# A change to a kernel

A Trainium2 kernel in raw Bass. Each change is traced through the code before it is run; then its result is given, and at the end why.

## The inputs

From the reference program:

~~~python
kernel_name = 'mk_xattn_seq_d1_seqx_r8_48d724'
~~~

The reference program's inputs, by name, type and shape:

~~~text
x: float32 [8, 256, 128]
ctx_768: float32 [8, 1601, 96]
L0_xattn_wq1: float32 [128, 1024]
L0_xattn_wk1: float32 [128, 1024]
L0_xattn_wv1: float32 [128, 1024]
L0_xattn_wo1: float32 [1024, 128]
L0_xattn_bo1: float32 [128]
L0_xattn_g1: float32 [128]
L0_xattn_b1: float32 [128]
L0_xattn_wq2: float32 [128, 1024]
L0_xattn_wk2: float32 [96, 1024]
L0_xattn_wv2: float32 [96, 1024]
L0_xattn_wo2: float32 [1024, 128]
L0_xattn_bo2: float32 [128]
L0_xattn_g2: float32 [128]
L0_xattn_b2: float32 [128]
L0_xattn_w_ff1: float32 [128, 1024]
L0_xattn_b_ff1: float32 [1024]
L0_xattn_w_ff2: float32 [512, 128]
L0_xattn_b_ff2: float32 [128]
L0_xattn_g3: float32 [128]
L0_xattn_b3: float32 [128]
~~~

## The kernel

This version passes the check below. Parts that the changes do not touch are left out, as marked.

~~~python
from contextlib import ExitStack
import concourse.bass as bass
from concourse import mybir
F32 = mybir.dt.float32
F32R = mybir.dt.float32r
ACT = mybir.ActivationFunctionType
ALU = mybir.AluOpType
AX = mybir.AxisListType
P = 128
AUG = 96
EPS = 1e-5
PAIR = 2
# ... lines 13 to 19 left out
        self.B, self.SQ, self.D = x.shape
# ... lines 21 to 30 left out
        self.FC = self.FF // P
# ... lines 32 to 58 left out
        self.b, self.bs, self.hp, self.np_ = b, bs, hp, np_
# ... lines 60 to 66 left out
def build(nc, x, ctx, w, out):
    sh = Shapes(x, ctx, w["wq1"], w["w_ff1"])
    B, SQ, D, H, NP_, QT, W, CT, DC = sh.B, sh.SQ, sh.D, sh.H, sh.NP, sh.QT, sh.W, sh.CT, sh.DC
    NSLAB, HC, FC, HD = sh.NSLAB, sh.HC, sh.FC, sh.HD
# ... lines 71 to 77 left out
    CROSS = Stage("cross", CT, [P] * CT, sh.CLAST, DC + 1, DC, 2, 4, 16,
                  [t % NSB for t in range(CT)] + [(t + 1) % NSB for t in range(CT)])
    STAGES = (SELF, CROSS)
    with ExitStack() as stack:
# ... lines 82 to 86 left out
        xs = sb("xs", [P, NSLAB, D])
# ... lines 88 to 98 left out
        mt = sb("mt", [P, 4, P])
        bo = sb("bo", [P, 3, D])
        bff1 = sb("bff1", [P, 2 * FC])
        raw = sb("raw", [P, 3, HD])
# ... lines 103 to 122 left out
        q_hi = sb("q_hi", [P, 4, W], F32R)
# ... lines 124 to 134 left out
        w1 = sb("w1", [P, 2, 2 * sh.FF], F32R)
        w1_hi, w1_lo = w1[:, 0], w1[:, 1]
# ... lines 137 to 142 left out
        dk_hi = flat(raw[:, 1:3]).bitcast(F32R)
        dk_lo = flat(w1[:])
        banks = [stack.enter_context(nc.psum_tensor(f"bank{i}", [P, 512], F32)) for i in range(8)]
        s_ps = banks[0:3]
        u_ps = banks[3]
        mx_ps = banks[4:6]
        o_ps = banks[6]
        m_ps = banks[7]
        mx_banks = {SELF: mx_ps[0:1], CROSS: mx_ps}
        FIRST_MX = (mx_ps[0], m_ps)
        FIRST_Q = (mx_ps[1], u_ps, o_ps, mx_ps[1])
        q_bank = {SELF: mx_ps[1], CROSS: m_ps}
        z_bank = {SELF: mx_ps[1], CROSS: m_ps}
        prep_ps = mx_ps[1]
        B_PS = (o_ps, m_ps, o_ps, m_ps)
# ... lines 158 to 161 left out
        wo_in, ff_in, mt_made, mt_step, bias_added = (
            sem(n) for n in ("wo_in", "ff_in", "mt_made", "mt_step", "bias_added"))
# ... lines 164 to 167 left out
        wr_ready, wr_done, wk_done, diff_done, d_ready, dhi_done, dlo_done, kap_ready, kap_done, qr_ready, qr_done = (
            sem(n) for n in ("wr_ready", "wr_done", "wk_done", "diff_done", "d_ready", "dhi_done", "dlo_done",
                             "kap_ready", "kap_done", "qr_ready", "qr_done"))
# ... lines 171 to 173 left out
        wff_ready, wff_hi, wff_lo = sem("wff_ready"), sem("wff_hi"), sem("wff_lo")
        LN = ("var_ready", "rstd_made", "stat_step", "row_step", "z_made", "zt_ready")
        S = {}
        for st in STAGES:
            S[st.name] = {n: sem(f"{st.name}_{n}") for n in (
                "scores_ready", "exp_done", "plo_done", "pv_done", "q_ready", "qhi_done", "qlo_done",
                "mx_ready", "mx_read", "quarter_ready", "negm_ready", "u_copied", "out_ready", "rden_made",
                "out_read", "half_added", "pair_added", "batch_added", "zhi_done", "zlo_done", "chi_done", "vhi_done",
                "vlo_done", "prow_in", "ctx_ready") + LN}
        for st in STAGES:
            S[st.name]["mrow_in"] = [sem(f"{st.name}_mrow_in{k}") for k in range(st.nq)]
        FFN = {n: sem(f"ff_{n}") for n in LN}
# ... lines 186 to 191 stand in the diff
                    body(Pair(b, b, hp, NP_), b == B - 1)
        def ahead_pairs(st):
            return [Pair(0, 0, n, NP_) for n in range(st.ahead)]
        def tile_ahead(st, pr, t, n, last):
            nxt = pr.next((t + n) // st.nt, last)
            return (nxt, (t + n) % st.nt) if nxt else None
        def first_tiles(st, n):
            return [(Pair(0, 0, i // st.nt, NP_), i % st.nt) for i in range(n)]
        def needs_prep(st, pr, last):
            return not last and pr.hp + st.ahead + 1 == NP_
        def mx_count(st, pr):
            return pr.g * st.mx_groups
        C0 = Pair(0, 0, 0, NP_)
        B_ORDER = (0, 2, 1, 3)
        A_ORDER = (0, 2, 1, 3)
        SELF_PREP = {(0, 0): ("wt", 0), (0, 1): ("wt", 1), (0, 2): ("wt", 2), (0, 4): ("wt", 3), (0, 5): ("a", 0),
# ... lines 208 to 211 left out
                     (B - 1, 3): ("cz", None)}
# ... lines 213 to 217 left out
        def caught_up(hp, t):
            n = sum(sum(c) for c in CATCH_UP[:hp]) + sum(CATCH_UP[hp][:t])
            out = []
            for i in range(n, n + CATCH_UP[hp][t]):
                pr = C0.next(1 + i // 16, False)
                out.append(("mx", (pr, range(i % 16, i % 16 + 1))))
            return out
        def start(st):
            if st is CROSS:
                return [("q", (C0.next(1, False), prep_ps))]
            p = [Pair(0, 0, n, NP_) for n in range(4)]
# ... lines 229 to 231 left out
        def plan(st, pr, last):
            steps = [[] for _ in range(st.nt)]
            nxt = pr.next(st.ahead, last)
            prep = needs_prep(st, pr, last)
            first = isinstance(pr.b, int) and pr.b == 0
            if st is SELF:
                before = pr.next(st.ahead - 1, last)
# ... lines 239 to 242 left out
                if first and pr.hp == 0:
                    steps[0] += [("b", 0), ("b", 1)]
                    steps[1].append(("wt1", 5))
                if first and pr.hp == 1:
                    steps[0] += [("b", 2), ("b", 3)]
                steps[0].append(("scale", 2))
                if nxt:
                    steps[1].append(("mx", (nxt, range(0, 1))))
                if prep:
                    steps[1].append(("z", None))
                if (pr.b, pr.hp) in SELF_PREP:
                    steps[1].append(SELF_PREP[pr.b, pr.hp])
                if last:
                    if pr.hp == 4:
                        steps[0].append(("cq", (C0, prep_ps)))
                    if pr.hp == 5:
                        steps[1].append(("qr", (C0, o_ps)))
                    for t in range(st.nt):
                        if (pr.hp, t) in C0_SHARES:
                            steps[t].append(("cmx", (C0, C0_SHARES[pr.hp, t])))
                steps[1].append(("out", None))
                return steps, nxt
            n0, n1 = 1, CT
            catching = first and pr.hp < len(CATCH_UP)
            if catching:
                for k in range(CT):
                    steps[k] += caught_up(pr.hp, k)
            if nxt:
                steps[6 if catching and pr.hp == 0 else 0].append(("q", (nxt, q_bank[st])))
                if not catching:
                    for k in range(n0, n1):
                        steps[k].append(("mx", (nxt, share(k - n0, n1 - n0))))
            steps[2].append(("out", None))
            steps[3].append(("scale", 1))
            if first:
                for k in range(CT):
                    if (pr.hp, k) in CROSS_FIRST:
                        steps[k].append(CROSS_FIRST[pr.hp, k])
            after = pr.next(1, last)
            if after:
                for k in range(4):
                    steps[(1 if pr.g == 0 else 5) + k].append(("kap", (after, k)))
            if pr.g == 0:
                steps[5].append(("qr", (after, m_ps)))
            if nxt:
                steps[10].append(("qr", (nxt, m_ps)))
            if prep:
                steps[4].append(("z", None))
                for k in range(4):
                    steps[5 + 2 * k].append(("prep", k))
# ... lines 293 to 298 stand in the diff
        CGROUPS = [range(0, 4), range(4, 8), range(8, 12), range(12, CT)]
        DGROUPS = [range(0, 3), range(3, 7), range(7, 10), range(10, CT)]
        KAP_IN = [slice(0, 7 * P), slice(7 * P, SKP)]
        KAP_DMAS, D_DMAS = 4, 2
        def dcols(n):
            return slice(DGROUPS[n][0] * P, (DGROUPS[n][-1] + 1) * P)
        def dwidth(n):
            return len(DGROUPS[n]) * P
        def m_row(pr):
            return slice(pr.hp % 2 * W, pr.hp % 2 * W + W)
# ... lines 309 to 318 left out
        WT_PS = (s_ps[0], s_ps[1], s_ps[2], s_ps[0], u_ps, o_ps)
        A_PS = (m_ps, mx_ps[0], o_ps, mx_ps[1])
        def bank_view(bank, c, rows=P):
            return bank[0:rows, 0:4 * c].rearrange("p (h c) -> p h c", h=4)
        def a_heads(t, i, c):
            k = A_ORDER[i]
            return heads(t, k % 2, k // 2, c)
        def b_bank(n):
            return B_PS[n] if n < 4 else o_ps
# ... lines 328 to 334 stand in the diff
        def ffx(c):
            t = wt[:, 0:2].rearrange("p a c d -> p (a c d)") if c % 2 == 0 else raw[:, 1:3].rearrange("p a c -> p (a c)")
            return t
        block = stack.enter_context(nc.Block())
        def load_context(sp, b):
            full = (CT - 1) * P
# ... lines 341 to 345 left out
        def load_end(sp, b, kp):
            sp.wait_ge(S["cross"]["vlo_done"], (b + 1) * len(SPLITS))
            high, low, end = (t.bitcast(F32) for t in (cn_hi[:, kp, CT - 1, :], cn_lo[:, kp, CT - 1, :], cn_end[:, kp, :]))
            sp.dma_start(end[0:sh.CLAST], high[0:sh.CLAST]).then_inc(end_in, 16)
            sp.dma_start(end[sh.CLAST:sh.CLAST + LEFT], low[TWICE:sh.CLAST]).then_inc(end_in, 16)
            sp.dma_start(high[sh.CLAST:P], low[sh.CLAST:P]).then_inc(end_in, 16)
        def mrows(sp, st):
            s = S[st.name]
            def row(pr):
# ... lines 355 to 359 left out
                for j in range(4):
                    if st is CROSS and isinstance(pr.g, int) and pr.g == 0:
                        sp.wait_ge(s["quarter_ready"], j + 1)
                    if st is SELF:
                        dst = q_hi[AUG:AUG + 1, q, j * P:(j + 1) * P]
# ... lines 365 to 367 left out
            def kap_rows(pr, n):
                sp.wait_ge(kap_done, 4 * pr.g + 2 * n + 2)
# ... lines 370 to 374 left out
            def d_rows(b, n):
                sp.wait_ge(dhi_done, 4 * b + n + 1)
                if b > 0:
                    sp.wait_ge(s["scores_ready"], (b * NP_ - 1) * CT + DGROUPS[n][-1] + 1)
# ... lines 379 to 381 left out
            def body(pr, last):
# ... lines 383 to 409 left out
            if st is CROSS:
                load_end(sp, 0, 0)
                sp.wait_ge(S["self"]["q_ready"], B * NP_)
# ... lines 413 to 418 left out
            if st is SELF:
                sp.wait_ge(w_ready, 6)
                sp.dma_start(raw[0:DC, 2, :], w["wv2"]).then_inc(w_in[2], 16)
                sp.wait_ge(b_made, 4)
                sp.dma_start(wo[:], w["wo2"].rearrange("(c p) d -> p c d", p=P)).then_inc(wo_in, 16)
            else:
                sp.wait_ge(wr_ready, 2)
                sp.dma_start(raw[:, 0, :], w["w_ff1"]).then_inc(ff_in, 16)
                sp.dma_start(w2[:], w["w_ff2"].rearrange("(c p) d -> p c d", p=P)).then_inc(ff_in, 16)
            pairs(sp, st, body)
        @block.sync
        def _(sp):
            for i, n in enumerate(("wq1", "wk1", "wv1")):
                sp.dma_start(raw[:, i, :], w[n]).then_inc(w_in[i], 16)
            sp.dma_start(wo[:], w["wo1"].rearrange("(c p) d -> p c d", p=P)).then_inc(wo_in, 16)
            sp.dma_start(xs[:, QT:], x[1:B].rearrange("b (t p) d -> p (b t) d", p=P)).then_inc(x_in, 16)
            load_context(sp, 0)
            for i, n in enumerate(("wq2", "wk2")):
                sp.wait_ge(w_ready, 2 * i + 2)
                sp.dma_start(raw[0:w[n].shape[0], i, :], w[n]).then_inc(w_in[i], 16)
# ... lines 439 to 445 left out
        def split_context(pool, b, kp, n):
            s, tiles = S["cross"], slice(SPLITS[n][0], SPLITS[n][-1] + 1)
# ... lines 448 to 454 left out
            nc.gpsimd.tensor_tensor(out=cn_lo[:, kp, tiles, 0:DC], in0=craw[:, tiles, :],
                                    in1=cn_hi[:, kp, tiles, 0:DC].bitcast(F32), op=ALU.subtract).then_inc(s["vlo_done"], 1)
        def difference_context(pool, b):
            pool.wait_ge(S["cross"]["ctx_ready"], 4 * (b + 1))
            pool.wait_ge(S["cross"]["vlo_done"], (b + 1) * len(SPLITS))
            for n, (t0, t1) in enumerate(((10, CT), (7, 10), (4, 7), (3, 4))):
                if n:
                    pool.wait_ge(diff_done, 4 * b + n)
                nc.gpsimd.tensor_tensor(out=craw[:, t0:t1, :], in0=craw[:, t0:t1, :], in1=craw[:, t0 - 3:t1 - 3, :],
                                        op=ALU.subtract).then_inc(diff_done, 1)
        @block.gpsimd
        def _(pool):
            g = nc.gpsimd
            def power(s, c, k, n):
                pool.wait_ge(s["var_ready"], c + 1)
                g.tensor_tensor(out=rstd[:, k, 0:n], in0=veps[:, k, 0:n], in1=mhalf[:, 0:n],
                                op=ALU.pow).then_inc(s["rstd_made"], 1)
            def add_pairs(st):
                s = S[st.name]
                def body(pr, last):
# ... lines 475 to 478 left out
                    if st is CROSS and not last and 1 <= pr.hp <= 5:
                        pool.wait_ge(s["pv_done"], pr.b * (NP_ * CT))
                        for n in (pr.hp - 1,) if pr.hp < 5 else (4, 5):
                            split_context(pool, pr.b + 1, (pr.bs + 1) % 2, n)
                        if pr.hp == 5:
                            difference_context(pool, pr.b + 1)
                    if not last and pr.hp == 0:
# ... lines 486 to 494 stand in the diff
                            pool.wait_ge(s["batch_added"], pr.b)
                        elif st is CROSS:
                            pool.wait_ge(S["self"]["batch_added"], B)
                        n = STAGES.index(st)
                        before = bo[:, n:n + 1, :].to_broadcast([P, QT, D])
# ... lines 500 to 526 left out
            power(S["self"], 0, 0, QT)
            pool.wait_ge(bias_in, 64)
            add_pairs(SELF)
            pool.wait_ge(S["self"]["pair_added"], B * NP_)
# ... lines 531 to 533 left out
            for c in range(4):
                if c == 2:
                    power(FFN, 3, 1, 4)
                pool.wait_ge(FFN["z_made"], c + 1 if c < 2 else 4)
# ... lines 538 to 541 left out
        def _(act):
            def copy(dst, src):
                return nc.scalar.activation(dst, src, ACT.Copy)
            def context_group(n, b, kp, bank):
                s = S["cross"]
                act.wait_ge(s["ctx_ready"], b * 4 + n + 1)
                cols = slice(CGROUPS[n][0] * P, CGROUPS[n][0] * P + width(n))
                copy(ct_hi[0:DC, kp, cols], bank[0:DC, 0:width(n)]).then_inc(s["chi_done"], 1)
            def wt_copy(i):
                if by_act(i):
                    m, k = i // 2, i % 2
                    act.wait_ge(w_ready, i + 1)
                    copy(wt[:, m, 4 * k:4 * k + 4, :], bank_view(WT_PS[i], P)).then_inc(w_act, 1)
            def a_high(i):
                act.wait_ge(a_ready, i + 1)
                copy(a_heads(a_hi, i, P), bank_view(A_PS[i], P)).then_inc(a_hi_done, 1)
            def d_high(n, b, bank):
# ... lines 559 to 561 left out
                copy(dk_hi[0:DC, dcols(n)], bank[0:DC, 0:dwidth(n)]).then_inc(dhi_done, 1)
            def kap_copy(pr, n, bank):
                act.wait_ge(kap_ready, 4 * pr.g + n + 1)
                copy(kap[:, dcols(n)], bank[:, 0:dwidth(n)]).then_inc(kap_done, 1)
# ... lines 566 to 570 left out
            def b_copy(n):
                if n >= 4:
                    act.wait_ge(b_made, n + 1)
                    act.wait_ge(bm_set, 3)
                    copy(b_heads(n), bank_view(b_bank(n), D, DC)).then_inc(b_copied, 1)
            def scale_out(s, g):
                act.wait_ge(s["rden_made"], g + 1)
                act.wait_ge(s["pair_added"], count(g))
                for hh, bank in enumerate((o_ps, m_ps)):
                    for j in range(QT):
                        i = nc.scalar.activation(o_sb[:, hh, j, :], bank[:, j * (D + 2):j * (D + 2) + D], ACT.Copy,
                                                 scale=rden[:, QT * hh + j:QT * hh + j + 1])
                i.then_inc(s["out_read"], 1)
            def z_parts(st, b, kp, bank):
                s = S[st.name]
                act.wait_ge(s["zt_ready"], b + 1)
# ... lines 587 to 590 left out
            def queries(st, pr, bank):
                s = S[st.name]
                act.wait_ge(s["q_ready"], pr.g + 1)
                copy(q_hi[:, pr.hp % st.nq, :], bank[:]).then_inc(s["qhi_done"], 1)
            def attention(st):
                s = S[st.name]
                def u_copy(g, k):
                    act.wait_ge(s["pv_done"], (g + 1) * st.nt)
                    act.wait_ge(s["out_ready"], count(g - 1))
                    copy(u_sb[0:st.drows, k, :], u_ps[0:st.drows, :]).then_inc(s["u_copied"], 1)
# ... lines 601 to 607 left out
                def body(pr, last):
                    steps, nxt = plan(st, pr, last)
                    for t in range(st.nt):
# ... lines 611 to 615 left out
                        for what, arg in steps[t]:
# ... lines 617 to 630 left out
                            if what == "dprep":
                                d_high(arg, pr.b + 1, o_ps)
                            if what == "kap" and st is SELF:
                                kap_copy(C0, arg, prep_ps)
                            if what == "kap" and st is CROSS:
                                kap_copy(*arg, m_ps)
# ... lines 637 to 642 left out
                            if what == "scale" and not (isinstance(pr.g, int) and pr.g < arg):
                                scale_out(s, pr.g - arg)
# ... lines 645 to 653 left out
                if st is CROSS:
                    scale_out(S["self"], B * NP_ - 1)
                pairs(act, st, body)
                u_copy(B * NP_ - 1, (NP_ - 1) % 2)
                if st is SELF:
                    scale_out(s, B * NP_ - 2)
# ... lines 660 to 667 left out
            for i in range(4):
                wt_copy(i)
            z_parts(SELF, 0, 0, prep_ps)
            for i in range(2):
                a_high(i)
            attention(SELF)
# ... lines 674 to 693 stand in the diff
                                         bias=bff1[:, FC + f:FC + f + 1]).then_inc(gelu_done, 1)
        @block.vector
        def _(dve):
            v = nc.vector
            def d_low(n, b, bank):
                dve.wait_ge(dhi_done, b * 4 + n + 1)
                v.tensor_tensor(out=dk_lo[0:DC, dcols(n)], in0=bank[0:DC, 0:dwidth(n)],
                                in1=dk_hi[0:DC, dcols(n)].bitcast(F32), op=ALU.subtract).then_inc(dlo_done, 1)
# ... lines 702 to 706 left out
            def wk_copy():
                dve.wait_ge(w_in[1], 32)
                v.tensor_copy(wk_r[:], raw[0:DC, 1, :]).then_inc(wk_done, 1)
# ... lines 710 to 714 left out
            def a_low(i):
                dve.wait_ge(a_hi_done, i + 1)
                v.tensor_tensor(out=a_heads(a_lo, i, P), in0=bank_view(A_PS[i], P),
                                in1=a_heads(a_hi, i, P).bitcast(F32), op=ALU.subtract).then_inc(a_lo_done, 1)
# ... lines 719 to 723 left out
            def a2_parts(i):
                k = A_ORDER[i]
                high, src = heads(a2_hi, k % 2, k // 2, DC), bank_view(prep_ps, DC)
                dve.wait_ge(a2_ready, i + 1)
                v.tensor_copy(high, src).then_inc(a2_hi_done, 1)
                dve.wait_ge(a2_hi_done, i + 1)
                v.tensor_tensor(out=heads(a2_lo, k % 2, k // 2, DC), in0=src, in1=high.bitcast(F32),
                                op=ALU.subtract).then_inc(a2_lo_done, 1)
# ... lines 732 to 736 left out
            def make_mt(parts):
                dve.wait_ge(consts, 3)
                for k, i in parts:
                    dve.wait_ge(gb_in[i], 32)
                    v.tensor_scalar(mt[:, k, :], fold[:], gcol[:, i:i + 1], None, ALU.mult).then_inc(mt_step, 1)
# ... lines 742 to 751 left out
            def ln_stats(s, tiles, c, k):
                ln_sums(s, tiles, k, range(len(tiles)))
                ln_variances(s, tiles, c, k)
            def ln_sums(s, tiles, k, part):
                for i in part:
                    v.bn_stats(stats[:, k, i, :], tiles[i]).then_inc(s["stat_step"], 1)
            def ln_variances(s, tiles, c, k):
                n = len(tiles)
                dve.wait_ge(s["stat_step"], c * (2 * n) + n)
                v.tensor_copy(veps[:, k, 0:1], stats[:, k, 0, 0:1])
                for i in range(n):
                    v.bn_aggr(mv[:, k, i, :], stats[:, k, i, :]).then_inc(s["stat_step"], 1)
                dve.wait_ge(s["stat_step"], c * (2 * n) + 2 * n)
                v.tensor_scalar(veps[:, k, 0:n], mv[:, k, 0:n, 1], EPS, None, ALU.add).then_inc(s["var_ready"], 1)
            def ln_rows(s, tiles, c, k, part=None):
                n = len(tiles)
                part = range(n) if part is None else part
                if part[0] == 0:
                    dve.wait_ge(s["rstd_made"], c + 1)
                for i in part:
                    v.tensor_scalar(z[:, k, i, :], tiles[i], mv[:, k, i, 0:1], rstd[:, k, i:i + 1],
                                    ALU.subtract, ALU.mult).then_inc(s["row_step"], 1)
                if part[-1] == n - 1:
                    dve.wait_ge(s["row_step"], c * n + n)
                    v.memset(z[:, k, 0:n, AUG:AUG + 1], 1.0).then_inc(s["z_made"], 1)
            def z_parts(st, b, kp, bank):
                s = S[st.name]
                dve.wait_ge(s["zhi_done"], b + 1)
                i = v.tensor_tensor(out=zt_lo[:, kp, :], in0=bank[:, 0:SQ],
                                    in1=zt_hi[:, kp, :].bitcast(F32), op=ALU.subtract)
                if st is SELF:
                    i = v.tensor_tensor(out=zn_lo[:, kp, :, :], in0=z[:, kp, 0:QT, :],
                                        in1=zn_hi[:, kp, :, :].bitcast(F32), op=ALU.subtract)
                i.then_inc(s["zlo_done"], 1)
            def denominators(st, g):
                s = S[st.name]
                dve.wait_ge(s["out_ready"], g + 1)
                for hh, bank in enumerate((o_ps, m_ps)):
                    den = bank[:, 0:QT * (D + 2)].rearrange("p (j c) -> p j c", j=QT)[:, :, D:D + 1]
                    i = v.reciprocal(rden[:, QT * hh:QT * hh + QT].rearrange("p (j o) -> p j o", o=1), den)
                i.then_inc(s["rden_made"], 1)
            def add_batch(st, b):
                s = S[st.name]
                dve.wait_ge(s["pair_added"], (b + 1) * NP_)
                rows = xs[:, bass.ds(b * QT, QT), :]
                v.tensor_tensor(out=rows, in0=o_sum[:], in1=rows, op=ALU.add).then_inc(s["batch_added"], 1)
            def next_norm(st, hp, t):
                if st is SELF and (hp, t) == (1, 1):
# ... lines 800 to 816 stand in the diff
                v.tensor_tensor(out=q_lo[0:st.qrows, k, :], in0=bank[0:st.qrows, :],
                                in1=q_hi[0:st.qrows, k, :].bitcast(F32), op=ALU.subtract).then_inc(s["qlo_done"], 1)
            def maxima(st, pr, groups, mx=None):
                s, k = S[st.name], pr.hp % st.nq
                mx = mx or mx_banks[st]
                for n in groups:
# ... lines 823 to 840 left out
            def attention(st):
                s = S[st.name]
                def low_part(pr, t):
                    k, kr = st.slot(pr.hp, t), st.lrows[t]
                    dve.wait_ge(s["exp_done"], pr.g * st.nt + t + 1)
                    v.tensor_tensor(out=p_lo[0:kr, k, :], in0=p_32[0:kr, k, :], in1=p_hi[0:kr, k, :].bitcast(F32),
                                    op=ALU.subtract).then_inc(s["plo_done"], 1)
                def body(pr, last):
                    steps, nxt = plan(st, pr, last)
                    for t in range(st.nt):
                        ahead = tile_ahead(st, pr, t, LEAD_DVE, last)
                        if ahead:
                            low_part(*ahead)
                        for what, arg in steps[t]:
                            if what == "z":
                                z_parts(st, pr.b + 1, (pr.bs + 1) % 2, z_bank[st])
                            if what == "dprep":
                                d_low(arg, pr.b + 1, o_ps)
# ... lines 859 to 871 left out
                                a2_parts(arg)
                            if what == "b":
                                b_copy(arg)
                            if what == "cz":
                                z_parts(CROSS, 0, 0, prep_ps)
                            if what == "cq":
# ... lines 878 to 883 stand in the diff
                            add_batch(st, pr.b - 1)
                        if st is SELF and (pr.b, pr.hp, t) == (1, 6, 1):
                            wk_copy()
                        if st is CROSS and isinstance(pr.g, int) and pr.g == 0 and t == 8:
                            add_batch(SELF, B - 1)
                        if t == 1 and pr.hp == 1 and not last:
                            if st is SELF and isinstance(pr.b, int) and pr.b == 0:
                                dve.wait_ge(x_in, 16)
                            if st is CROSS and isinstance(pr.b, int):
                                dve.wait_ge(S["self"]["batch_added"], B)
                            ln_stats(s, row_tiles(pr.b + 1), pr.b + 1, (pr.bs + 1) % 2)
                        if t == 1 and pr.hp == 2 and not last:
                            ln_rows(s, row_tiles(pr.b + 1), pr.b + 1, (pr.bs + 1) % 2)
                        if last:
# ... lines 898 to 909 left out
                for pr, t in first_tiles(st, LEAD_DVE):
                    low_part(pr, t)
                if st is CROSS:
                    denominators(SELF, B * NP_ - 1)
                pairs(dve, st, body)
# ... lines 915 to 939 stand in the diff
                ff_add(1)
                gated(3)
                ff_add(2)
                ff_add(3)
            def low(c):
                dve.wait_ge(ffz_hi, c + 1)
                v.tensor_tensor(out=q_lo[:, c, :], in0=t_ps[c][:], in1=q_hi[:, c, :].bitcast(F32),
                                op=ALU.subtract).then_inc(ffz_lo, 1)
            def gated(c, between=()):
                dve.wait_ge(ff2_ready, count(c - 1))
                for f in range(FC):
                    dve.wait_ge(gelu_done, FC * c + f + 1)
                    dve.wait_ge(ff1_ready, 2 * (FC * c + f) + 2)
                    v.scalar_tensor_tensor(out=ffx(c)[:, f * 512:(f + 1) * 512], in0=lin_ps[f % 2][:],
                                           scalar=bff1[:, f:f + 1], in1=p_32[:, f % 2, :],
                                           op0=ALU.add, op1=ALU.mult).then_inc(act_done, 1)
                    if f < len(between):
                        between[f]()
# ... lines 958 to 965 left out
            ln_stats(S["self"], row_tiles(0), 0, 0)
            wt_copy(0)
            ln_rows(S["self"], row_tiles(0), 0, 0)
# ... lines 969 to 977 left out
        def _(pe):
            mm = nc.tensor.matmul
            def three(dst, k_hi, k_lo, m_hi, m_lo, first=True, last=True):
                mm(dst, k_hi, m_hi, start=first, stop=False)
                mm(dst, k_hi, m_lo, start=False, stop=False)
                return mm(dst, k_lo, m_hi, start=False, stop=last)
            def context_group(n, b, kp, bank):
                s = S["cross"]
# ... lines 986 to 1001 left out
            def kap_fill(pr, n, bank):
# ... lines 1003 to 1006 left out
                if pr.g == 1 and n == 0:
                    pe.wait_ge(S["self"]["out_read"], B * NP_)
                if pr.g > 1 and n == 0:
                    pe.wait_ge(S["cross"]["out_read"], pr.g - 1)
                    if pr.hp == NP_ - 2 and pr.b < B - 1:
                        pe.wait_ge(S["cross"]["zlo_done"], pr.b + 2)
                pe.wait_ge(kap_done, 4 * pr.g + n)
                mm(bank[:, 0:dwidth(n)], wk_r[:, pr.hp * P:(pr.hp + 1) * P], dk_lo[0:DC, dcols(n)],
                   start=True, stop=True).then_inc(kap_ready, 1)
            def query_rest(pr, bank):
                if pr.g == 0:
                    pe.wait_ge(S["self"]["out_read"], B * NP_ - 4)
                else:
                    pe.wait_ge(kap_done, 4 * max(pr.g, 2))
                    if pr.g >= 2:
                        pe.wait_ge(S["cross"]["qlo_done"], pr.g + 1)
# ... lines 1023 to 1028 stand in the diff
                m, k = i // 2, i % 2
                if k == 0:
                    pe.wait_ge(w_in[m], 16)
                if i == 3:
                    pe.wait_ge(w_dve, 1)
                if i == 4:
# ... lines 1035 to 1037 left out
                for j in range(4):
                    ins = mm(bank_view(WT_PS[i], P)[:, j, :], raw[:, m, (4 * k + j) * P:(4 * k + j + 1) * P],
                             mt[:, (0, 1, 0)[m], :], start=True, stop=True)
                ins.then_inc(w_ready, 1)
            def a_fill(i):
# ... lines 1043 to 1051 left out
                r = slice(64 * odd, 64 * odd + 64)
                for j in range(4):
                    c = 4 * half + j
                    ins = mm(bank_view(A_PS[i], P)[:, j, :], wt[r, 0, c, :], wt[r, 1, c, :], start=True, stop=True)
# ... lines 1056 to 1058 left out
            def prep_copied(pr):
                before = (pr.b, pr.hp - 1) if pr.hp else (pr.b - 1, NP_ - 1)
# ... lines 1061 to 1065 left out
                if what == "ctx":
                    pe.wait_ge(S["cross"]["chi_done"], i + 1)
# ... lines 1068 to 1071 left out
                if what == "kap":
                    pe.wait_ge(kap_done, i + 1)
# ... lines 1074 to 1085 left out
            def a2_fill(i):
# ... lines 1087 to 1090 left out
                r = slice(64 * odd, 64 * odd + 64)
                for j in range(4):
                    c = 4 * half + j
                    ins = mm(bank_view(prep_ps, DC)[:, j, :], wt[r, 0, c, :], wt[r, 1, c, 0:DC],
                             start=True, stop=True)
                ins.then_inc(a2_ready, 1)
            def b_fill(n):
                k, rows = B_ORDER[n % 4], P if n < 4 else DC
# ... lines 1099 to 1108 left out
                if n == 4:
                    pe.wait_ge(wo_in, 32)
                    pe.wait_ge(wt2_dve, 6)
                    pe.wait_ge(S["self"]["out_read"], B * NP_)
# ... lines 1113 to 1115 left out
                r = slice(64 * odd, 64 * odd + 64)
                for j in range(4):
                    c = 4 * half + j
                    ins = mm(bank_view(b_bank(n), D, rows)[:, j, :], wt[r, 2, c, 0:rows], wo[r, c, :],
                             start=True, stop=True)
                ins.then_inc(b_made, 1)
            def z_transposed(st, b, kp, n_queries, n_out, bank):
# ... lines 1123 to 1125 left out
                if st is CROSS:
                    pe.wait_ge(s["out_read"], n_out)
                for j in range(QT):
                    ins = nc.tensor.transpose(bank[:, j * P:(j + 1) * P], z[:, kp, j, :], ident[:])
                ins.then_inc(s["zt_ready"], 1)
            def outputs(st, g, hp, n_queries):
                s = S[st.name]
                pe.wait_ge(s["u_copied"], g + 1)
                pe.wait_ge(s["out_read"], count(g))
                if st is CROSS:
# ... lines 1136 to 1141 stand in the diff
                    h = hp * PAIR + hh
                    for j in range(QT):
                        c = hh * SQ + j * P
                        ins = mm(bank[:, j * (D + 2):(j + 1) * (D + 2)], u_sb[0:st.drows, hp % 2, c:c + P], bm[0:st.drows, h, :],
                                 start=True, stop=True)
                ins.then_inc(s["out_ready"], 1)
            def queries(st, pr, bank, n_back=None):
# ... lines 1149 to 1152 left out
                if st is CROSS:
                    pe.wait_ge(s["out_read"], count(pr.g - st.ahead - 1))
                    if pr.g >= 2:
                        pe.wait_ge(kap_done, 4 * max(pr.g - 1, 2))
                        pe.wait_ge(qr_done, pr.g)
                ah_all, al_all = (a_hi, a_lo) if st is SELF else (a2_hi, a2_lo)
                for hh in range(PAIR):
# ... lines 1160 to 1162 left out
                    mm(dst, ah_all[:, h, :], zh, start=True, stop=False)
                    mm(dst[0:st.qrows], al_all[:, h, 0:st.qrows], zh, start=False, stop=False)
                    ins = mm(dst, ah_all[:, h, :], zl, start=False, stop=True)
                ins.then_inc(s["q_ready"], 1)
            def maxima(st, pr, groups, mx=None):
                s, kp, k = S[st.name], pr.bs % 2, pr.hp % st.nq
                mx = mx or mx_banks[st]
                for n in groups:
# ... lines 1171 to 1175 left out
                    if st is SELF:
                        for j in range(QT):
                            c = (QT * n + j) * P
                            ins = mm(mx[n % len(mx)][:, j * SQ:(j + 1) * SQ], q_hi[:, k, c:c + P], zt_hi[:, kp, :],
                                     start=True, stop=True)
                    else:
                        c, x0, xw = n // 4 * P, MX0[n % 4], MXW[n % 4]
                        ins = mm(mx[n % len(mx)][:, 0:xw], q_hi[0:DC, k, c:c + P], ct_hi[0:DC, kp, x0:x0 + xw],
                                 start=True, stop=True)
                    ins.then_inc(s["mx_ready"], 1)
            def attention(st):
                s = S[st.name]
                def scores(pr, t):
# ... lines 1189 to 1197 left out
                    if st is SELF:
                        mm(dst[:], zt_hi[:, kp, c], q_hi[:, k, :], start=True, stop=False)
                        mm(dst[:], zt_hi[:, kp, c], q_lo[:, k, :], start=False, stop=False)
                        mm(dst[:], zt_lo[:, kp, c], q_hi[:, k, :], start=False, stop=True).then_inc(s["scores_ready"], 1)
# ... lines 1202 to 1212 left out
                    for part, q in enumerate((q_hi, q_lo)):
                        for hh in range(PAIR):
                            h = slice(hh * SQ, hh * SQ + SQ)
                            ins = mm(dst[:, h], x_stat[2 * hh + part][:, c], q[:, k, h], start=False, stop=(part, hh) == (1, 1),
                                     skip_group_check=t >= NSB)
                    ins.then_inc(s["scores_ready"], 1)
                def values(pr, t):
                    kp, k, kr = pr.bs % 2, st.slot(pr.hp, t), st.krows[t]
                    dst = u_ps[0:st.drows, :]
# ... lines 1222 to 1226 left out
                    if st is CROSS and t == CT - 1:
                        if pr.hp == 0:
                            pe.wait_ge(end_in, 48 * (pr.b + 1))
                        mm(dst, cn_hi[:, kp, t, 0:DC + 1], p_hi[:, k, :], start=False, stop=False)
# ... lines 1231 to 1233 left out
                        mm(dst, cn_end[0:n, kp, 0:DC + 1], p_lo[0:n, k, :], start=False, stop=True).then_inc(s["pv_done"], 1)
# ... lines 1235 to 1239 left out
                    mm(dst, vh, p_hi[0:kr, k, :], start=t == 0, stop=False)
                    mm(dst, vl, p_hi[0:kr, k, :], start=False, stop=False)
                    pe.wait_ge(s["plo_done"], pr.g * st.nt + t + 1)
                    mm(dst, vh, p_lo[0:kr, k, :], start=False, stop=t == st.nt - 1).then_inc(s["pv_done"], 1)
                def body(pr, last):
                    steps, nxt = plan(st, pr, last)
                    for t in range(st.nt):
                        ahead = tile_ahead(st, pr, t, LEAD_PE, last)
# ... lines 1248 to 1250 left out
                        for what, arg in steps[t]:
                            if what == "z":
                                z_transposed(st, pr.b + 1, (pr.bs + 1) % 2, nxt.g + 1, pr.g, z_bank[st])
                            if what == "prep":
                                if arg == 0:
                                    pe.wait_ge(s["out_read"], pr.g)
                                context_group(arg, pr.b + 1, (pr.bs + 1) % 2, o_ps)
                            if what == "dprep":
                                if arg == 0:
                                    pe.wait_ge(s["out_read"], pr.g)
# ... lines 1261 to 1266 stand in the diff
                                if st is SELF:
                                    prep_copied(pr)
                                    if isinstance(pr.g, int) and pr.g == 0:
                                        pe.wait_ge(a_lo_done, 4)
                                queries(st, *arg)
                            if what == "mx":
# ... lines 1273 to 1275 left out
                            if what == "cmx":
                                if arg[1][0] == 0:
                                    pe.wait_ge(s["mx_read"], B * NP_ * st.mx_groups)
                                    pe.wait_ge(S["cross"]["qlo_done"], 1)
# ... lines 1280 to 1284 left out
                            if what in ("wt", "a", "ctx", "wr", "d", "kap", "cz") and st is SELF:
                                after.append((what, arg))
                            if what == "out" and not (isinstance(pr.g, int) and pr.g == 0):
                                args = (pr.g - 1, (pr.hp - 1) % NP_, nxt.g + 1 if nxt else B * NP_)
                                if st is SELF:
                                    after.append(("out", args))
                                else:
                                    if isinstance(pr.g, int) and pr.g == 1:
                                        pe.wait_ge(b_copied, 8)
                                    if pr.hp == NP_ - st.ahead and not last:
                                        pe.wait_ge(s["chi_done"], 4 * (pr.b + 2))
                                    if pr.hp == NP_ - 1 and not last:
# ... lines 1297 to 1322 left out
                else:
                    pe.wait_ge(S["self"]["exp_done"], B * NP_ * QT)
# ... lines 1325 to 1335 left out
                    if what == "a1":
                        a_fill(arg)
                for pr, t in first_tiles(st, LEAD_PE):
                    scores(pr, t)
                if st is CROSS:
                    outputs(SELF, B * NP_ - 1, NP_ - 1, B * NP_)
# ... lines 1342 to 1357 stand in the diff
                first(2)
                transposed(3)
                second(1)
                first(3)
                second(2)
# ... lines 1363 to 1376 stand in the diff
                              q_lo[:, c, :]).then_inc(ff1_ready, 1)
            def second(c):
                pe.wait_ge(act_done, FC * (c + 1))
                pe.wait_ge(ff_added, count(c - 1))
                for j in range(4):
                    for f in range(FC):
                        ins = mm(ff2_ps[c % 2][:, j * D:(j + 1) * D], ffx(c)[:, f * 512 + j * P:f * 512 + (j + 1) * P],
                                 w2[:, f, :], start=f == 0, stop=f == FC - 1)
# ... lines 1385 to 1411 left out
~~~

## The check

Each version is built for the chip and then run in the instruction-level simulator with its race detector on. The run must end, and the outputs must be finite and agree with the reference within bounds. A version can fail by a data race, a semaphore race, a deadlock, NaN or inf, wrong values, a read of memory that it has not written, or a refusal by the build. The simulator fills memory that was never written with NaN and refuses most reads of bytes that still belong to an earlier tile.

## Change 1, to the kernel above

~~~diff
--- before.py
+++ after.py
@@ -186,6 +186,14 @@
         ff1_ready, gelu_done, act_done, ff2_ready, ff_added = (
             sem(n) for n in ("ff1_ready", "gelu_done", "act_done", "ff2_ready", "ff_added"))
         ffz_hi, ffz_lo = sem("ffz_hi"), sem("ffz_lo")
+        FFN_POWER = (2, 3, 6)
+        FFN_NORM = {(0, 6): ("sums", 0, (0, 1)), (0, 9): ("sums", 0, (2, 3)), (1, 6): ("var", 0, ()),
+                    (1, 8): ("sums", 1, (0, 1)), (1, 10): ("sums", 1, (2, 3)), (2, 6): ("var", 1, ()),
+                    (3, 4): ("rows", 0, (0,)), (3, 6): ("rows", 0, (1,)), (3, 8): ("rows", 0, (2,)),
+                    (3, 10): ("rows", 0, (3,)), (4, 4): ("rows", 1, (0,)), (4, 6): ("rows", 1, (1,)),
+                    (4, 8): ("rows", 1, (2,)), (4, 10): ("rows", 1, (3,)), (5, 4): ("sums", 2, (0, 1)),
+                    (5, 6): ("sums", 2, (2, 3)), (5, 8): ("var", 2, ()), (7, 9): ("rows", 2, (0, 1)),
+                    (7, 11): ("rows", 2, (2, 3))}
         def pairs(eng, st, body):
             for b in range(B):
                 for hp in range(NP_):
@@ -293,6 +301,12 @@
             if pr.hp + st.ahead == NP_ and not last:
                 for k in range(4):
                     steps[6 + 2 * k].append(("dprep", k))
+            if last and pr.hp == NP_ - 2:
+                steps[10].append(("w1", 0))
+                steps[12].append(("w1", 1))
+            if last and pr.hp == NP_ - 1:
+                steps[5].append(("ffz", 0))
+                steps[8].append(("ffz", 1))
             return steps, nxt
         def share(k, n):
             return range(16 * k // n, 16 * (k + 1) // n)
@@ -328,7 +342,7 @@
         def b_heads(n):
             k = B_ORDER[n % 4]
             return heads(bm, k % 2, k // 2, D)[0:P if n < 4 else DC]
-        t_ps = [s_ps[2], u_ps, o_ps, m_ps]
+        t_ps = [m_ps, m_ps, o_ps, m_ps]
         gate_ps = [s_ps[0], mx_ps[0]]
         lin_ps = [s_ps[1], mx_ps[1]]
         ff2_ps = [s_ps[2], u_ps]
@@ -486,9 +500,9 @@
                         power(s, pr.b + 1, (pr.bs + 1) % 2, QT)
                     if last and st is SELF and pr.hp == 0:
                         power(S["cross"], 0, 0, QT)
-                    if last and st is CROSS and pr.hp == NP_ - 1:
-                        for c in range(3):
-                            power(FFN, c, c % 2, 4)
+                    if last and st is CROSS and pr.hp in FFN_POWER:
+                        c = FFN_POWER.index(pr.hp)
+                        power(FFN, c, c % 2, 4)
                     pool.wait_ge(s["out_read"], pr.g + 1)
                     if pr.hp == 0:
                         if not (isinstance(pr.b, int) and pr.b == 0):
@@ -674,20 +688,16 @@
             attention(CROSS)
             act.wait_ge(consts, 5)
             nc.scalar.activation(gelu_probe[:], zeros[:, 0, :], ACT.Gelu)
-            for k in range(2):
-                act.wait_ge(wff_ready, k + 1)
-                copy(w1_hi[:, k * 512:(k + 1) * 512], s_ps[k][:]).then_inc(wff_hi, 1)
             def high(c):
                 act.wait_ge(FFN["zt_ready"], c + 1)
                 copy(q_hi[:, c, :], t_ps[c][:]).then_inc(ffz_hi, 1)
-            high(0)
-            scale_out(S["cross"], B * NP_ - 1)
-            high(1)
             act.wait_ge(bias_in, 64)
             for c in range(4):
                 if c >= 2:
                     high(c)
                 for f in range(FC):
+                    if (c, f) == (0, 2):
+                        scale_out(S["cross"], B * NP_ - 1)
                     act.wait_ge(ff1_ready, 8 * c + 2 * f + 1)
                     act.wait_ge(act_done, count(FC * c + f - 1))
                     nc.scalar.activation(p_32[:, f % 2, :], gate_ps[f % 2][:], ACT.Gelu,
@@ -800,17 +810,25 @@
                     ln_stats(S["cross"], row_tiles(0), 0, 0)
                 if st is SELF and (hp, t) == (2, 1):
                     ln_rows(S["cross"], row_tiles(0), 0, 0)
-                if st is CROSS and hp == NP_ - 1:
-                    if t == 4:
-                        ln_stats(FFN, chunk_tiles(0), 0, 0)
-                    if t == 5:
-                        ln_stats(FFN, chunk_tiles(1), 1, 1)
-                    if t == 6:
-                        ln_rows(FFN, chunk_tiles(0), 0, 0)
-                    if t == 7:
-                        ln_rows(FFN, chunk_tiles(1), 1, 1)
-                    if t == 8:
-                        ln_stats(FFN, chunk_tiles(2), 2, 0)
+                if st is CROSS and (hp, t) in FFN_NORM:
+                    what, c, part = FFN_NORM[hp, t]
+                    if what == "sums":
+                        ln_sums(FFN, chunk_tiles(c), c % 2, part)
+                    if what == "var":
+                        ln_variances(FFN, chunk_tiles(c), c, c % 2)
+                    if what == "rows":
+                        ln_rows(FFN, chunk_tiles(c), c, c % 2, part)
+            def w1_parts(k):
+                dve.wait_ge(wff_ready, k + 1)
+                cols = slice(k * 512, (k + 1) * 512)
+                v.tensor_copy(w1_hi[:, cols], m_ps[:]).then_inc(wff_hi, 1)
+                dve.wait_ge(wff_hi, k + 1)
+                v.tensor_tensor(out=w1_lo[:, cols], in0=m_ps[:], in1=w1_hi[:, cols].bitcast(F32),
+                                op=ALU.subtract).then_inc(wff_lo, 1)
+            def ffz_parts(c):
+                dve.wait_ge(FFN["zt_ready"], c + 1)
+                v.tensor_copy(q_hi[:, c, :], t_ps[c][:]).then_inc(ffz_hi, 1)
+                low(c)
             def queries(st, pr, bank):
                 s, k = S[st.name], pr.hp % st.nq
                 dve.wait_ge(s["qhi_done"], pr.g + 1)
@@ -878,6 +896,10 @@
                                 queries(CROSS, *arg)
                             if what == "cmx":
                                 maxima(CROSS, *arg)
+                            if what == "w1":
+                                w1_parts(arg)
+                            if what == "ffz":
+                                ffz_parts(arg)
                             if what == "out" and not (isinstance(pr.g, int) and pr.g == 0):
                                 denominators(st, pr.g - 1)
                         if t == 0 and pr.hp == 2 and not (isinstance(pr.b, int) and pr.b == 0):
@@ -915,25 +937,17 @@
             def chunk_tiles(c):
                 return [xs[:, 4 * c + i, :] for i in range(4)]
             def feed_forward():
-                for k in range(2):
-                    dve.wait_ge(wff_hi, k + 1)
-                    cols = slice(k * 512, (k + 1) * 512)
-                    v.tensor_tensor(out=w1_lo[:, cols], in0=s_ps[k][:], in1=w1_hi[:, cols].bitcast(F32),
-                                    op=ALU.subtract).then_inc(wff_lo, 1)
-                low(0)
-                denominators(CROSS, B * NP_ - 1)
-                low(1)
-                add_batch(CROSS, B - 1)
-                dve.wait_ge(S["cross"]["batch_added"], B)
-                rows2, rows3 = chunk_tiles(2), chunk_tiles(3)
-                gated(0, [lambda: ln_sums(FFN, rows3, 1, range(0, 2)),
-                          lambda: ln_sums(FFN, rows3, 1, range(2, 4)),
-                          lambda: ln_variances(FFN, rows3, 3, 1),
-                          lambda: ln_rows(FFN, rows2, 2, 0, range(0, 2))])
-                gated(1, [lambda: ln_rows(FFN, rows2, 2, 0, range(2, 4)),
-                          lambda: ln_rows(FFN, rows3, 3, 1, range(0, 2)),
-                          lambda: ln_rows(FFN, rows3, 3, 1, range(2, 4))])
+                rows3 = chunk_tiles(3)
+                def last_sums(part):
+                    dve.wait_ge(S["cross"]["batch_added"], B)
+                    ln_sums(FFN, rows3, 1, part)
+                gated(0, [lambda: None, lambda: denominators(CROSS, B * NP_ - 1)])
+                gated(1, [lambda: add_batch(CROSS, B - 1),
+                          lambda: last_sums(range(0, 2)),
+                          lambda: last_sums(range(2, 4)),
+                          lambda: ln_variances(FFN, rows3, 3, 1)])
                 low(2)
+                ln_rows(FFN, rows3, 3, 1)
                 ff_add(0)
                 gated(2)
                 low(3)
@@ -1023,6 +1037,13 @@
                 h = pr.hp * PAIR
                 mm(bank[0:2 * QROWS, 0:SQ], wq_r[:, h:h + PAIR, :], zt_hi[:, pr.bs % 2, :],
                    start=True, stop=True).then_inc(qr_ready, 1)
+            def w1_fill(k):
+                if k == 0:
+                    pe.wait_ge(ff_in, 32)
+                    pe.wait_ge(kap_done, 4 * B * NP_)
+                else:
+                    pe.wait_ge(wff_lo, 1)
+                mm(m_ps[:], mt[:, 3, :], raw[:, 0, k * 512:(k + 1) * 512], start=True, stop=True).then_inc(wff_ready, 1)
             def wr_fill(i):
                 mm(prep_ps[:], mt[:, 2, :], raw[:, 0, i * 512:(i + 1) * 512], start=True, stop=True).then_inc(wr_ready, 1)
             def wt_fill(i):
@@ -1136,6 +1157,10 @@
                     pe.wait_ge(s["qlo_done"], n_queries)
                     pe.wait_ge(kap_done, 4 * min(g + 2, B * NP_))
                     pe.wait_ge(qr_done, min(g + 3, B * NP_))
+                if st is CROSS and g == B * NP_ - 2:
+                    pe.wait_ge(wff_lo, 2)
+                if st is CROSS and g == B * NP_ - 1:
+                    pe.wait_ge(ffz_lo, 2)
                 if st is SELF and g == B * NP_ - 4:
                     pe.wait_ge(qr_done, 1)
                 for hh, bank in enumerate((o_ps, m_ps)):
@@ -1261,6 +1286,10 @@
                                 d_group(arg, pr.b + 1, o_ps)
                             if what == "kap" and st is CROSS:
                                 kap_fill(*arg, m_ps)
+                            if what == "w1":
+                                w1_fill(arg)
+                            if what == "ffz":
+                                transposed(arg)
                             if what == "qr":
                                 query_rest(*arg)
                             if what == "q":
@@ -1342,16 +1371,11 @@
                     pe.wait_ge(s["qlo_done"], 2)
                 pairs(pe, st, body)
             def feed_forward():
-                pe.wait_ge(ff_in, 32)
                 pe.wait_ge(S["cross"]["exp_done"], B * NP_ * CT)
-                for k in range(2):
-                    mm(s_ps[k][:], mt[:, 3, :], raw[:, 0, k * 512:(k + 1) * 512],
-                       start=True, stop=True).then_inc(wff_ready, 1)
-                transposed(0)
+                pe.wait_ge(wff_lo, 2)
+                first(0, range(0, 2))
                 outputs(CROSS, B * NP_ - 1, NP_ - 1, B * NP_)
-                transposed(1)
-                pe.wait_ge(wff_lo, 2)
-                first(0)
+                first(0, range(2, FC))
                 first(1)
                 transposed(2)
                 second(0)
@@ -1363,14 +1387,17 @@
                 second(3)
             def transposed(c):
                 pe.wait_ge(FFN["z_made"], c + 1)
-                if c >= 2:
+                if c < 2:
+                    pe.wait_ge(S["cross"]["out_read"], B * NP_ - 1)
+                    pe.wait_ge(ffz_lo, c)
+                else:
                     pe.wait_ge(S["cross"]["out_read"], B * NP_)
                 for i in range(4):
                     ins = nc.tensor.transpose(t_ps[c][:, i * P:(i + 1) * P], z[:, c % 2, i, :], ident[:])
                 ins.then_inc(FFN["zt_ready"], 1)
-            def first(c):
+            def first(c, part=range(FC)):
                 pe.wait_ge(ffz_lo, c + 1)
-                for f in range(FC):
+                for f in part:
                     pe.wait_ge(act_done, count(FC * c + f - 1))
                     for bank, col in ((gate_ps[f % 2], (FC + f) * P), (lin_ps[f % 2], f * P)):
                         three(bank[:], w1_hi[:, col:col + P], w1_lo[:, col:col + P], q_hi[:, c, :],
~~~

### Trace

1. Hunks in order.
 - FFN_POWER and FFN_NORM: tables of pool pairs and DVE slots in the last CROSS batch.
 - plan: "w1" at steps 10 and 12 of pair NP_-2; "ffz" at steps 5 and 8 of pair NP_-1.
 - t_ps[0:2] move from s_ps[2], u_ps to m_ps.
 - Pool: three FFN powers spread over hp 2, 3, 6.
 - ACT: w1_hi copies, high(0) and high(1) removed; the last scale_out moves to (c,f)=(0,2).
 - DVE: next_norm reads the table; w1_parts and ffz_parts added; two dispatch lines.
 - DVE feed_forward: denominators, add_batch and chunk 3 norm placed between gated steps.
 - PE: w1_fill (mt[:,3], raw[:,0], m_ps); two waits in outputs; dispatch; feed_forward reordered; transposed waits; first takes `part`.

2. Sizes. Self maxima put QT blocks of SQ in a 512 bank with W = 2·SQ, so SQ=256 and QT=2. Four chunks of four slabs make 16 slabs, so B=8. FFN_NORM uses hp 0 to 7, consistent with NP_=8 and 64 pairs. `steps[12]` exists, since `range(12, CT)` is a group.

3. Is chunk data final when sums run? CROSS add_batch(b-1) runs at t 0 of hp 2 in batch b. At batch 7, hp 0, batches 0 to 5 are added. Chunks 0, 1, 2 are batches 0-1, 2-3, 4-5. All are final. Chunk 3 needs batches 6 and 7; `last_sums` waits `batch_added` >= B after `add_batch(CROSS, B - 1)`. Closed.

4. Norm counters. sums 0 gives stat_step 4 and var 0 waits 0+4, then adds 4 (waits 8). Sums 1 reaches 12; var 1 waits 12, then 16. Sums 2 reaches 20; var 2 waits 20. Chunk 3 waits 28. Row parts (0,),(1,),(2,),(3,) take `rstd_made` at part 0 and memset at part 3 after row_step c·4+4. z_made is 1 at (3,10), 2 at (4,10), 3 at (7,11).

5. Can the pool deadlock on power? It reaches body hp 2 after out_read of the hp 1 pair, which ACT gives at hp 2 step 3; var 0 was at (1,6), and rows 0 wait at (3,4). Body hp 3 begins after hp 3 step 3; var 1 was (2,6), rows 1 at (4,4). Body hp 6 begins after hp 6 step 3; var 2 was (5,8), rows 2 at (7,9). The hp 0 wait for batch_added 7 is met at DVE hp 2 t 0, before any of these. No cycle.

6. Reuse of slot 0. var 2 at (5,8) overwrites veps and mv slot 0; DVE waited rstd_made 1 at (3,4), and row_step for chunk 0 at (3,10). rows 2 at (7,9) overwrite z[:,0], read by transposed(0); DVE waited `FFN["zt_ready"]` >= 1 in ffz_parts(0) at step 5. z[:,1] is rewritten after low(2), past zt_ready 2. CROSS's own norms are `not last`, so none interleave. Closed.

7. w1 aliases dk_lo: `dk_lo = flat(w1[:])`. Does w1_parts overwrite dk_lo while kap_fill still reads it? For the last pair the kap steps are 5 to 8 of hp 6. w1_fill(0) waits `kap_done` >= 4·64=256, the last pair's 4·63+4. kap_done follows kap_ready, fired by the reading matmul. DVE writes only after wff_ready 1. Closed. No later dprep exists because it requires `not last`.

8. m_ps around w1. w1_fill(0) comes after all kap copies have read m_ps. At hp 6 there is no nxt (ahead 2), hence no q or qr there. w1_fill(1) waits wff_lo 1, the DVE subtraction that reads m_ps last. The next writer is outputs(62) at hp 7 step 2, with `pe.wait_ge(wff_lo, 2)`. Both DVE operations have one PSUM input; the copy to w1_hi has the form of a2_parts and the read-after-write is guarded by wff_hi. raw[:,0] and w2 are covered by ff_in 32. The printed code does not show make_mt's call for mt[:,3]; old feed_forward printed no wait on it either. The new reader is in the final batch, after many DVE handshakes, but that call is unseen.

9. m_ps around ffz. transposed(0) waits out_read 63, so outputs(62) has been read by ACT, and by DVE through rden_made. transposed(1) waits ffz_lo 1. outputs(63) waits ffz_lo 2 before writing m_ps. transposed(2) and (3) wait out_read 64. Bank pairs are ordered.

10. q_hi and q_lo slots 0 and 1, written at hp 7. With the printed 4 taken as nq, hp 7 uses slot 3 and hp 6 slot 2. Slots 0 and 1 were last read by hp 4 and 5 scores and by maxima. Those matmuls precede transposed(0) on PE, and the Trainium skill's TensorE page states that matmuls complete in program order, so zt_ready covers the write-after-read. ACT's earlier writes were observed through qhi_done. Closed.

11. ffz_hi now has increments 1, 2 from DVE and 3, 4 from ACT. Can a wait be met by the wrong one? low(0) and low(1) wait 1 and 2. ACT's high(2) waits zt_ready 3, which PE fires after waiting ffz_lo 2, itself after ffz_hi 2. So the increments are ordered. wff_hi is DVE only.

12. Progress in the body. PE step 5 of hp 7 waits ACT's scale at step 3, the same relation kap uses. PE step 8 waits DVE step 5. DVE at 5 first needs exp of tile 5+LEAD_DVE, for which PE has issued scores up to its own lead. LEAD values are unseen, but PE is three steps further on. The w1 pair 10/12 has a two-step gap.

13. feed_forward progress. PE: wff_lo 2, first(0,f 0-1) with act_done 0, then outputs(63). These need u_copied 64 (ACT, before Gelu) and out_read 63. ACT does Gelu f 0 and 1, then scale_out(63), waiting rden_made 64. DVE does gated f 0, f 1, then denominators, waiting out_ready 64. PE reaches that without waiting DVE's gated results. Gelu f 2 waits act_done 1. All close. `lambda: None` fills slot 0 correctly.
 Then gated(1): add_batch waits pair_added 64; the pool follows out_read 64. var 3 gives var_ready 4; pool power 3 comes at its c==2, after z_made 1 and 2. low(2) waits ACT's high(2), after ACT's c=1 Gelus, whose last waits act_done 6. ln_rows 3 waits rstd_made 4. PE second(0), needed by ff_add(0), does not need rows 3.

14. Removed orderings. wff_lo and ffz_lo once told PE that DVE had left attention. Gelu writes p_32, read by low_part. Those reads increment plo_done, which values waits on before ff1_ready exists; the final tile's lines are partly unseen. s_ps and mx banks are written after the retained exp_done wait. transposed(0) and (1) no longer touch s_ps[2] or u_ps, so the running scores and values there survive.

15. Names: low, chunk_tiles and transposed are defined at function level and called only when attention or feed_forward runs; the invoking lines are below those definitions or left out.

16. Weighing. No fault survives. The riskiest access is the w1_parts write over dk_lo during hp 6, closed by `pe.wait_ge(kap_done, 4 * B * NP_)`; second is q_hi slots 0 and 1, closed by zt_ready. Remaining doubt lies in unseen LEAD values, the mt[:,3] producer and the last tile's plo wait. The forecast is a pass.

Verdict before the run: it passes the check (chance of passing: 80 in 100).

### Result

The version passed the check. It also gave the right result on a Trainium2 chip.

## Why change 1 passed

A near version failed with a data race:

~~~text
RaceCondition: Single-core race (core 0)
READ(xs) without proper synchronization with prior op WRITE(xs) which is DVE instruction #2875, but this READ is only synchronized with DVE instructions through #2874.
Prior Instruction I-14743 : DVE TensorTensor wait:S[cross_pair_added]>=64 out=[dt.float32@xs_set+1792:[[2048, 128], [1, 256]]] in=[dt.float32@o_sum_set:[[256, 128], [1, 256]], dt.float32@xs_set+1792:[[2048, 128], [1, 256]]] op=AluOpType.add  update:S[cross_batch_added]++1
Current Instruction I-14752 : DVE BNStats out=[dt.float32@stats_set+36:[[48, 128], [1, 6]]] in=[dt.float32@xs_set+1792:[[2048, 128], [1, 128]]]  update:S[ff_stat_step]++1
~~~

From that version to this one:

~~~diff
--- before.py
+++ after.py
@@ -939,8 +939,11 @@
             def feed_forward():
                 rows3 = chunk_tiles(3)
+                def last_sums(part):
+                    dve.wait_ge(S["cross"]["batch_added"], B)
+                    ln_sums(FFN, rows3, 1, part)
                 gated(0, [lambda: None, lambda: denominators(CROSS, B * NP_ - 1)])
                 gated(1, [lambda: add_batch(CROSS, B - 1),
-                          lambda: ln_sums(FFN, rows3, 1, range(0, 2)),
-                          lambda: ln_sums(FFN, rows3, 1, range(2, 4)),
+                          lambda: last_sums(range(0, 2)),
+                          lambda: last_sums(range(2, 4)),
                           lambda: ln_variances(FFN, rows3, 3, 1)])
                 low(2)
~~~

The place where it could most easily break is the norm of chunk 3. `add_batch(CROSS, B - 1)` runs in the first gap of `gated(1)` and writes the last batch of `xs`; the `ln_sums` calls on `rows3` read it back on the same engine. In the passing version each goes through `last_sums`, whose `dve.wait_ge(S["cross"]["batch_added"], B)` orders the read after that add.

The near version called `ln_sums` directly. Its message names the pair: the add I-14743, writing `xs_set+1792` and incrementing `cross_batch_added`, and the BNStats I-14752 reading the same offset, "only synchronized with DVE instructions through #2874", one short of #2875. Offset 1792 is slab 14 at 128 columns a slab, so the call is the one with `range(2, 4)`. The lines that differ add just that wait. The kernel before the change had it too, after its `add_batch`.

The rule comes from the message, and the Trainium skill's VectorE page agrees that queue order alone does not make a same-engine read-after-write safe. That page also measured that one intervening DVE op removes the stale read, and two gated `scalar_tensor_tensor` and the two BNStats of `range(0, 2)` lie between the named pair here; the near version on a chip is not run.

The reuse of `m_ps` and of `dk_lo` holds through the `wff_lo`, `ffz_lo`, `out_read` and `kap_done` waits.

The trace in hindsight. Step 3 decided it, quoting the `batch_added` wait that the near version lacked; step 16 ranked `dk_lo` as riskier.

Step 5 is false where the add at hp 2 t 0 comes "before any of these": var 0 at (1,6) precedes it. The conclusion stands, since `rows` 0 at (3,4) comes later.

Step 3 closed chunks 0 to 2 on finality alone. For chunk 2, Pool's wait for `batch_added` 7, its power and the DVE `rstd_made` wait at (3,4) order the reads at (5,4).

Steps 2 and 10 inferred sizes and `nq`; steps 8, 12 and 14 rested partly on left-out lines. The result settles the doubts over `mt[:,3]`, the LEAD values and the last tile for this run.

To carry over. When a VectorE accumulate into a buffer and its next VectorE reader are moved into gaps between other work, check that a wait that covers the accumulate (on its own semaphore, or through another engine that waited for it) or an explicit drain still stands before the first read of those bytes.
